# A change to a kernel

A Trainium2 kernel in Tile for eight cores. Each change is traced through the code before it is run; then its result is given, and at the end why.

## The inputs

From the reference program:

~~~python
kernel_name = 'mk_metaformer_d2_conv_nhwc256_r4_7118b2'
~~~

The reference program's inputs, by name, type and shape, before any split over the cores:

~~~text
x: bfloat16 [8, 56, 56, 64]
L0_conv_qkv_w: bfloat16 [192, 64]
L0_conv_qkv_b: bfloat16 [192]
L0_conv_lepe_w: bfloat16 [64, 1, 3, 3]
L0_conv_lepe_b: bfloat16 [64]
L0_conv_out_w: bfloat16 [64, 64]
L0_conv_out_b: bfloat16 [64]
L0_ffn_router_w: bfloat16 [8, 64]
L0_ffn_w1: bfloat16 [8, 64, 64]
L0_ffn_b1: bfloat16 [8, 64]
L0_ffn_w2: bfloat16 [8, 64, 64]
L0_ffn_b2: bfloat16 [8, 64]
L1_conv_kernel: bfloat16 [3, 3, 64, 64]
L1_ffn_gate_w: bfloat16 [64, 8]
L1_ffn_gate_b: bfloat16 [8]
L1_ffn_W1: bfloat16 [8, 64, 128]
L1_ffn_b1: bfloat16 [8, 128]
L1_ffn_W2: bfloat16 [8, 128, 64]
L1_ffn_b2: bfloat16 [8, 64]
~~~

## The kernel

This version passes the check below.

~~~python
import numpy as np
from contextlib import ExitStack
from concourse import mybir
import concourse.bass as bass
F32 = mybir.dt.float32
BF = mybir.dt.bfloat16
F16 = mybir.dt.float16
U32 = mybir.dt.uint32
ALU = mybir.AluOpType
AF = mybir.ActivationFunctionType
AX = mybir.AxisListType
P, T, C = 112, 28, 64
NR = 49
HP = 58
GT = 448
def input_shard_spec():
    return {"x": (("core_a", "core_b", "hbm"), None, None, None)}
def _consts():
    ident = np.eye(128, dtype=np.float16)
    hm = np.zeros((64, 4), np.float32)
    ee = np.zeros((64, 4, 128), np.float32)
    pool = np.zeros((P, 7), np.float16)
    for h in range(8):
        hm[h * 8:(h + 1) * 8, h % 4] = 0.125
        ee[h * 8:(h + 1) * 8, h // 2, (h % 2) * 64:(h % 2) * 64 + 64] = 1.0
    for p in range(P):
        pool[p, (p % 56) // 8] = 1.0
    sel = np.zeros((128, 12, 128), np.float16)
    for u in range(4):
        sel[2 * u, u, :64] = 1.0
        sel[2 * u + 1, u, 64:] = 1.0
    for u in range(8):
        sel[u, 4 + u, :] = 1.0
    cen = (np.eye(64) - np.ones((64, 64)) / 64).astype(np.float16)
    return ident, hm, ee, cen, pool, sel
def kernel(tc, ins, outs):
    nc = tc.nc
    out = outs[0]
    V, S, G, PE, SP = nc.vector, nc.scalar, nc.gpsimd, nc.tensor, nc.sync
    ident_n, hm_n, ee_n, cen_n, pool_n, sel_n = _consts()
    c_ident = nc.inline_tensor(ident_n, name="c_ident")
    c_hm = nc.inline_tensor(hm_n, name="c_hm")
    c_ee = nc.inline_tensor(ee_n, name="c_ee")
    c_pool = nc.inline_tensor(pool_n, name="c_pool")
    c_sel = nc.inline_tensor(sel_n, name="c_sel")
    c_cen = nc.inline_tensor(cen_n, name="c_cen")
    NOSYNC = mybir.DependencyInfo(mybir.DependencyClass.NoSync, mybir.DependencyReason.DATA)
    def after(a, b):
        tc.add_manual_dep(a.ins, b.ins.name, NOSYNC, reason="order")
    with ExitStack() as st:
        cp = st.enter_context(tc.sbuf_pool(name="cp", bufs=1))
        def load(shape, dt, src, name, eng=SP):
            t = cp.tile(shape, dt, name=name)
            eng.dma_start(out=t[:], in_=src)
            return t
        x = cp.tile([P, T, C], BF, name="x_bf")
        xsrc = ins["x"][:, :, :, :].flatten().rearrange("(t p c) -> p t c", p=P, t=T)
        for g in range(4):
            (SP, S)[g % 2].dma_start(out=x[:, g * 7:g * 7 + 7, :], in_=xsrc[:, g * 7:g * 7 + 7, :])
        wqkv = load([64, 3, 64], BF, ins["L0_conv_qkv_w"][:, :].rearrange("(w o) c -> o w c", o=64), "wqkv")
        ident = load([128, 128], F16, c_ident[:, :], "ident", S)
        wqT_b = cp.tile([65, 3, 64], BF, name="wqT_b")
        SP.dma_start(out=wqT_b[64:65, :, :], in_=ins["L0_conv_qkv_b"][:].rearrange("(o w c) -> o w c", o=1, w=3))
        poolm = load([P, 7], F16, c_pool[:, :], "poolm")
        hm = load([64, 4], F32, c_hm[:, :], "hm")
        bq = load([64, 2], BF, ins["L0_conv_qkv_b"][0:128].rearrange("(w o) -> o w", o=64), "bq")
        ee32 = load([64, 4, 128], F32, c_ee[:, :, :], "ee32")
        wo = load([64, 64], BF, ins["L0_conv_out_w"][:, :], "wo")
        lw = load([64, 9], BF, ins["L0_conv_lepe_w"][:, :, :, :].rearrange("c a h w -> c (a h w)"), "lw")
        lb = load([64, 1], BF, ins["L0_conv_lepe_b"][:].rearrange("(c o) -> c o", o=1), "lb")
        ob = load([64, 1], BF, ins["L0_conv_out_b"][:].rearrange("(c o) -> c o", o=1), "ob")
        cen = load([64, 64], F16, c_cen[:, :], "cen")
        sel = load([128, 12, 128], F16, c_sel[:, :, :], "sel")
        rw = load([8, 64], BF, ins["L0_ffn_router_w"][:, :], "rw")
        w1a = cp.tile([65, 8, 64], BF, name="w1a")
        SP.dma_start(out=w1a[0:64], in_=ins["L0_ffn_w1"][:, :, :].rearrange("e i o -> i e o"))
        SP.dma_start(out=w1a[64:65], in_=ins["L0_ffn_b1"][:, :].rearrange("(a e) o -> a e o", a=1))
        w2a = load([128, 4, 64], BF, ins["L0_ffn_w2"][:, :, :].rearrange("(p two) h d -> (two h) p d", two=2), "w2a")
        b2a = load([8, 64], BF, ins["L0_ffn_b2"][:, :], "b2a")
        kw = load([64, 9, 64], BF, ins["L1_conv_kernel"][:, :, :, :].rearrange("a b i o -> i (a b) o"), "kw")
        gw = cp.tile([65, 8], BF, name="gw")
        SP.dma_start(out=gw[0:64], in_=ins["L1_ffn_gate_w"][:, :])
        SP.dma_start(out=gw[64:65], in_=ins["L1_ffn_gate_b"][:].rearrange("(o e) -> o e", o=1))
        w1b = cp.tile([65, 8, 128], BF, name="w1b")
        SP.dma_start(out=w1b[0:64], in_=ins["L1_ffn_W1"][:, :, :].rearrange("e i o -> i e o"))
        SP.dma_start(out=w1b[64:65], in_=ins["L1_ffn_b1"][:, :].rearrange("(a e) o -> a e o", a=1))
        w2b = load([128, 8, 64], BF, ins["L1_ffn_W2"][:, :, :].rearrange("e h d -> h e d"), "w2b")
        b2b = load([8, 64], BF, ins["L1_ffn_b2"][:, :], "b2b")
        def h16(src, shape, name, eng=G):
            t = cp.tile(shape, F16, name=name)
            eng.tensor_copy(t[:], src[:])
            return t
        mhalf = cp.tile([128, T], F32, name="mhalf")
        G.memset(mhalf[:], -0.5)
        phalf = cp.tile([64, 2], F32, name="phalf")
        G.memset(phalf[:], 0.5)
        wqkv_h = h16(wqkv, [64, 3, 64], "wqkv_h", V)
        wqT = cp.tile([65, 3, 64], F16, name="wqT")
        wqTf = cp.tile([65, 2, 64], F32, name="wqTf")
        bdiag = cp.tile([128, 4, 128], BF, name="bdiag")
        nb3 = cp.tile([128, 4], F32, name="nb3")
        vT = cp.tile([128, HP * HP], F16, name="vT")
        V.memset(vT[64:128], 0.0)
        vTs = vT[:].rearrange("c (h w) -> c h w", w=HP)
        zT = cp.tile([128, HP * HP], F16, name="zT")
        V.memset(zT[64:128], 0.0)
        zTs = zT[:].rearrange("c (h w) -> c h w", w=HP)
        kT = cp.tile([64, NR * 64], F16, name="kT")
        qm = cp.tile([64, NR, 4, 64], F16, name="qm")
        va = cp.tile([64, NR, 4, 17], F16, name="va")
        idx = cp.tile([NR, 8], U32, name="idx")
        xR = cp.tile([65, NR, 64], F16, name="xR")
        V.memset(xR[64:65], 1.0)
        V.memset(va[:, :, :, 16:17], 1.0)
        def rstd_(var, eps, pool, n):
            rs = pool.tile([P, n], F32, name="rs")
            G.tensor_scalar(rs[:], var, 1.0 / C, eps, ALU.mult, ALU.add)
            G.tensor_tensor(out=rs[:], in0=rs[:], in1=mhalf[0:P, 0:n], op=ALU.pow)
            return rs
        with tc.psum_pool(name="ps1", bufs=1) as ps, tc.sbuf_pool(name="lnp", bufs=1) as lnp:
            def ptw(shape, dt=F16):
                return ps.tile(shape, dt, name="ptw", bufs=2)
            def pqt(shape, dt=F32):
                return ps.tile(shape, dt, name="pq", bufs=3)
            pxr = ps.tile([64, NR], F32, name="pxr")
            xn = lnp.tile([P, T, C], F16, name="xn")
            xr = lnp.tile([65, NR], F32, name="xr")
            G.memset(xr[64:65, :], 64.0)
            def ln1(g):
                sl = slice(g * 7, g * 7 + 7)
                sm = lnp.tile([P, 7], F32, name="sm", bufs=2)
                xc = lnp.tile([P, 7, C], F32, name="xc", bufs=2)
                sq = lnp.tile([P, 7, C], F32, name="sq", bufs=2)
                vr = lnp.tile([P, 7], F32, name="vr", bufs=2)
                V.tensor_reduce(sm[:], x[:, sl, :], AX.X, ALU.add)
                V.tensor_scalar(sm[:], sm[:], 1.0 / C, None, ALU.mult)
                V.tensor_tensor(out=xc[:], in0=x[:, sl, :], in1=sm[:].unsqueeze(2).broadcast_to([P, 7, C]), op=ALU.subtract)
                S.activation(sq[:], xc[:], AF.Square)
                V.tensor_reduce(vr[:], sq[:], AX.X, ALU.add)
                rs = rstd_(vr[:], 1e-6, lnp, 7)
                V.tensor_tensor(out=xn[:, sl, :], in0=xc[:], in1=rs[:].unsqueeze(2).broadcast_to([P, 7, C]), op=ALU.mult)
            for g in range(4):
                ln1(g)
                if g == 0:
                    for w in range(3):
                        pt = ptw([64, 64])
                        PE.transpose(pt[:], wqkv_h[:, w, :], ident[0:64, 0:64])
                        S.copy(wqT[0:64, w, :], pt[:])
                    V.tensor_copy(wqT[64:65], wqT_b[64:65])
                    V.tensor_copy(wqTf[:], wqT[:, 0:2, :])
                if g == 1:
                    wsq = lnp.tile([64, 2, 64], F32, name="wsq")
                    V.tensor_tensor(out=wsq[:], in0=wqkv[:, 0:2, :], in1=wqkv[:, 0:2, :], op=ALU.mult)
                    qx = lnp.tile([64, 2], F32, name="qx")
                    V.tensor_reduce(qx[:], wsq[:], AX.X, ALU.add)
                    G.tensor_tensor(out=qx[:], in0=qx[:], in1=phalf[:], op=ALU.pow)
                    bn = lnp.tile([64, 2], F32, name="bn")
                    V.tensor_scalar(bn[:], bq[:], -1.0, None, ALU.mult)
                    V.tensor_tensor(out=bn[:], in0=bn[:], in1=bq[:], op=ALU.max)
                    V.tensor_scalar(qx[:], qx[:], 8.05, None, ALU.mult)
                    V.tensor_tensor(out=qx[:], in0=qx[:], in1=bn[:], op=ALU.add)
                    qp = lnp.tile([64, 1], F32, name="qp")
                    V.tensor_tensor(out=qp[:], in0=qx[:, 0:1], in1=qx[:, 1:2], op=ALU.mult)
                    V.tensor_scalar(qp[:], qp[:], 0.2525, 1e-6, ALU.mult, ALU.add)
                    pB = ptw([128, 4], F32)
                    for p in range(4):
                        PE.matmul(pB[:, p:p + 1], ee32[:, p, :], qp[:])
                    bb = lnp.tile([128, 4], BF, name="bb")
                    V.tensor_copy(bb[:], pB[:])
                    V.tensor_scalar(nb3[:], bb[:], -3.0000015, None, ALU.mult)
                    bbf = lnp.tile([128, 4], F32, name="bbf")
                    V.tensor_copy(bbf[:], bb[:])
                    for p in range(4):
                        V.tensor_scalar(bdiag[:, p, :], ident[:], bbf[:, p:p + 1], None, ALU.mult)
            for t in range(T):
                hr = t // 4
                PE.matmul(pxr[:, hr * 7:hr * 7 + 7], xn[:, t, :], poolm[:], start=(t % 4 == 0), stop=(t % 4 == 3))
            V.tensor_copy(xr[0:64], pxr[:])
            qr = lnp.tile([64, 2, NR], F32, name="qr")
            for w in range(2):
                pr = ptw([64, NR], F32)
                PE.matmul(pr[:], wqTf[:, w, :], xr[:])
                V.tensor_scalar(qr[:, w, :], pr[:], 1.0 / 64, None, ALU.mult)
            pa = ptw([NR, NR], F32)
            PE.matmul(pa[:], qr[:, 0, :], qr[:, 1, :])
            ar = lnp.tile([NR, NR], F32, name="ar")
            V.tensor_copy(ar[:], pa[:])
            am = lnp.tile([NR, 8], F32, name="am")
            V.max(am[:], ar[:])
            V.max_index(idx[:], am[:], ar[:])
            ev = [0]
            def evac(dst, src, sc=None):
                ev[0] += 1
                if ev[0] % 2:
                    S.activation(dst, src, AF.Copy, scale=1.0 if sc is None else sc)
                elif sc is None:
                    V.tensor_copy(dst, src)
                else:
                    V.tensor_scalar(dst, src, sc, None, ALU.mult)
            for hr in range(7):
                rs_ = slice(hr * 7, hr * 7 + 7)
                pt = ps.tile([64, 4, P], F16, name="ptp", bufs=2)
                for j in range(4):
                    PE.transpose(pt[:, j, :], xn[:, hr * 4 + j, :], ident[0:P, 0:P])
                evac(xR[0:64, rs_, :].rearrange("c wr (hp wp) -> c hp wr wp", wp=8),
                     pt[:].rearrange("c t p -> c (t p)").rearrange("c (hp wr wp) -> c hp wr wp", hp=8, wp=8))
                reg = xR[:, rs_, :]
                pq = pqt([64, GT])
                PE.matmul(pq[:], wqT[:, 1, :], reg)
                evac(kT[:, hr * GT:(hr + 1) * GT], pq[:])
                pv = pqt([64, 7, 64])
                for wr in range(7):
                    PE.matmul(pv[:, wr, :], reg[:, wr], wqT[:, 2, :])
                evac(va[:, rs_, :, 0:16], pv[:].rearrange("q r (p c) -> q r p c", c=16))
                if hr == 0:
                    pq = pqt([64, GT])
                    PE.matmul(pq[:], wqT[:, 0, :], reg)
                    for h in range(4):
                        evac(qm[:, rs_, h, :], pq[:].rearrange("c (r q) -> c r q", q=64), hm[:, h:h + 1])
        cwTs = [cp.tile([128, GT], F16, name="cwT%d" % i) for i in range(4)]
        cwn = [0]
        wo_h = cp.tile([64, 64], F16, name="wo_h")
        wo_p = cp.tile([64, 2, 4, 8], F16, name="wo_p")
        rw_h = cp.tile([8, 64], F16, name="rw_h")
        lw_f = cp.tile([64, 9], F32, name="lw_f")
        lb_h = cp.tile([64, 1], F16, name="lb_h")
        identb = cp.tile([128, 128], BF, name="identb")
        woT = cp.tile([64, 64], F16, name="woT")
        woTp = cp.tile([32, 2, 64], F16, name="woTp")
        rwT = cp.tile([64, 8], F16, name="rwT")
        at = cp.tile([128, 9, 64], F16, name="at")
        bcol = cp.tile([64, 1], F32, name="bcol")
        w1a_h = cp.tile([128, 8, 64], F16, name="w1a_h")
        w2a_h = cp.tile([128, 4, 64], F16, name="w2a_h")
        b2a_h = cp.tile([8, 64], F16, name="b2a_h")
        gw_h = cp.tile([65, 8], F16, name="gw_h")
        kb = cp.tile([128, 9, 64], F16, name="kb")
        w1b_h = cp.tile([128, 8, 128], F16, name="w1b_h")
        w2b_h = cp.tile([128, 8, 64], F16, name="w2b_h")
        b2b_h = cp.tile([8, 64], F16, name="b2b_h")
        def setup():
            G.tensor_copy(wo_h[:], wo[:])
            G.tensor_copy(wo_p[:], wo[:].rearrange("o (p two d) -> o two p d", two=2, d=8))
            G.tensor_copy(rw_h[:], rw[:])
            for t in cwTs:
                G.memset(t[:], 0.0)
                yield 1
            G.memset(at[64:128], 0.0)
            G.memset(kb[64:128], 0.0)
            yield 1
            G.tensor_copy(lw_f[:], lw[:])
            G.tensor_copy(lb_h[:], lb[:])
            G.tensor_copy(identb[:], ident[:])
            for ts_ in (vTs, zTs):
                G.memset(ts_[0:64, 0:1, :], 0.0)
                G.memset(ts_[0:64, HP - 1:HP, :], 0.0)
                G.memset(ts_[0:64, :, 0:1], 0.0)
                G.memset(ts_[0:64, :, HP - 1:HP], 0.0)
            yield 2
            pt = pss.tile([64, 256], F16, name="pst", bufs=2)
            PE.transpose(pt[:, 0:64], wo_h[:], ident[0:64, 0:64])
            for par in range(2):
                PE.transpose(pt[0:32, 64 + 64 * par:128 + 64 * par], wo_p[:, par].rearrange("o p d -> o (p d)"), ident[0:64, 0:64])
            PE.transpose(pt[:, 192:200], rw_h[:], ident[0:8, 0:8])
            yield 2
            S.copy(woT[:], pt[:, 0:64])
            S.copy(woTp[:], pt[0:32, 64:192].rearrange("c (a o) -> c a o", a=2))
            S.copy(rwT[:], pt[:, 192:200])
            pb = pss.tile([64, 1], F32, name="pst", bufs=2)
            PE.matmul(pb[:], woT[:], lb_h[:])
            yield 2
            V.tensor_tensor(out=bcol[:], in0=pb[:], in1=ob[:], op=ALU.add)
            for k in range(9):
                G.tensor_scalar(at[0:64, k, :], woT[:], lw_f[:, k:k + 1], None, ALU.mult)
            yield 1
            for t in yTa + yTb:
                G.memset(t[64:128], 0.0)
                G.memset(t[64:65], 1.0)
                yield 2
            G.memset(w1a_h[64:128], 0.0)
            G.tensor_copy(w1a_h[0:65], w1a[:])
            yield 2
            G.tensor_copy(w2a_h[:], w2a[:])
            G.tensor_copy(b2a_h[:], b2a[:])
            G.tensor_copy(gw_h[:], gw[:])
            yield 4
            G.tensor_scalar(kb[0:64], kw[:], 0.0, 2.0, ALU.is_ge, ALU.mult)
            yield 4
            G.tensor_scalar(kb[0:64], kb[0:64], -1.0, None, ALU.add)
            yield 4
            G.memset(w1b_h[64:128], 0.0)
            yield 4
            G.tensor_copy(w1b_h[0:65], w1b[:])
            yield 4
            G.tensor_copy(w2b_h[:], w2b[:])
            G.tensor_copy(b2b_h[:], b2b[:])
        xo = cp.tile([P, 7, 4, C], BF, name="xo")
        yTa, yTb = [], []
        for i in range(6):
            ta = cp.tile([128, GT], F16, name="yT%d" % i)
            (yTa, yTb)[i % 2].append(ta)
        pss = st.enter_context(tc.psum_pool(name="pss", bufs=1))
        aw = st.enter_context(tc.sbuf_pool(name="aw", bufs=2))
        pw = st.enter_context(tc.sbuf_pool(name="pw", bufs=2))
        dr = st.enter_context(tc.tile_pool(name="dr", bufs=2, space=bass.MemoryType.DRAM))
        NU = 98
        lock, late, got = [], [], [None]
        tail = []
        kgs, vgs, U, pog, aTg, x1g, x2g, x3g, cwA, cwB, xfg = ({} for _ in range(11))
        def stQ(g):
            rs_ = slice(g * 7, g * 7 + 7)
            pq = pss.tile([64, GT], F32, name="pst", bufs=2)
            PE.matmul(pq[:], wqT[:, 0, :], xR[:, rs_, :])
            yield 2
            src = pq[:].rearrange("c (r q) -> c r q", q=64)
            for h in range(4):
                S.activation(qm[:, rs_, h, :], src, AF.Copy, scale=hm[:, h:h + 1])
                yield 1
        def stV(g):
            pq = pss.tile([64, GT], F32, name="pst", bufs=2)
            PE.matmul(pq[:], wqT[:, 2, :], xR[:, g * 7:g * 7 + 7, :].rearrange("c wr (hp wp) -> c hp wr wp", wp=8))
            yield 2
            S.copy(vTs[0:64, 1 + 8 * g:9 + 8 * g, 1:57], pq[:].rearrange("c (h w) -> c h w", w=56))
        def gather(r):
            kg = aw.tile([64, 4, 64], F16, name="kg", bufs=5)
            vg = aw.tile([128, 2, 4, 17], F16, name="vg", bufs=8)
            late = []
            for i in range(4):
                Q = S if r < 1 and i >= 2 else SP
                rv = Q.value_load(idx[r:r + 1, i:i + 1], min_val=0, max_val=NR - 1)
                Q.dma_start(out=kg[:, i, :], in_=kT[:, bass.ds(rv * 64, 64)])
                def vl(Q=Q, rv=rv, i=i):
                    Q.dma_start(out=vg[(i % 2) * 64:(i % 2) * 64 + 64, i // 2, :, :], in_=va[:, bass.ds(rv, 1), :, :])
                if r < 1:
                    late.append(vl)
                else:
                    vl()
            for f in late:
                f()
            kgs[r], vgs[r] = kg, vg
        def scores(u):
            r, b = divmod(u, 2)
            d = {"sp": pss.tile([128, 2, 256], F32, name="sp", bufs=4)}
            if u >= 14:
                PE.matmul(d["sp"][:], bdiag[:, 0, :], bdiag[:], start=True, stop=True, skip_group_check=True)
            for j in range(2):
                PE.matmul(d["sp"][:, j, :], qm[b * 32:b * 32 + 32, r, 2 * j:2 * j + 2, :], kgs[r][b * 32:b * 32 + 32],
                          start=(j == 0), stop=True, skip_group_check=True)
            d["mk"] = aw.tile([128, 2, 32], F32, name="mk", bufs=5)
            d["nm"] = aw.tile([128, 2], F32, name="nm", bufs=5)
            d["nm2"] = aw.tile([128, 2], F32, name="nm2", bufs=5)
            d["et"] = aw.tile([128, 2], F32, name="et", bufs=4)
            d["e"] = aw.tile([128, 2, 256], F32, name="e", bufs=6)
            U[u] = d
        def mx(u, it):
            for j in range(2):
                V.max(U[u]["mk"][:, j, it * 8:it * 8 + 8], U[u]["sp"][:, j, :])
        def sgn(u, it):
            d = U[u]
            sg = aw.tile([128, 2, 256], BF, name="sg", bufs=6)
            for j in range(2):
                S.activation(sg[:, j, :], d["sp"][:, j, :], AF.Sign, bias=d["mk"][:, j, it * 8 + 7:it * 8 + 8], scale=-1.0)
            d["sg"] = sg
        def acc(u):
            d = U[u]
            sg = d["sg"]
            for j in range(2):
                PE.matmul(d["sp"][:, j, :], bdiag[:, 2 * (u % 2) + j, :], sg[:, j, :], start=False, stop=True, skip_group_check=True)
        lastexp = [None]
        def first(u):
            d = U[u]
            mx(u, 0)
            V.tensor_scalar(d["nm"][:], d["mk"][:, :, 0], -1.0, None, ALU.mult)
            G.tensor_tensor(out=d["nm2"][:], in0=d["nm"][:], in1=nb3[:, 2 * (u % 2):2 * (u % 2) + 2], op=ALU.add)
            for j in range(2):
                S.activation(d["e"][:, j, :], d["sp"][:, j, :], AF.Exp, bias=d["nm"][:, j:j + 1])
            sgn(u, 0)
        def last(u):
            d = U[u]
            mx(u, 3)
            V.tensor_tensor(out=d["et"][:], in0=d["mk"][:, :, 31], in1=d["nm2"][:], op=ALU.add)
        def eexp(u):
            lastexp[0] = S.activation(U[u]["et"][:], U[u]["et"][:], AF.Exp)
        def mask(u, j):
            d = U[u]
            if j == 0:
                d["mm"] = aw.tile([128, 2, 256], F16, name="mm")
                d["pp"] = aw.tile([128, 2, 256], F16, name="pp", bufs=5)
            G.tensor_scalar(d["mm"][:, j, :], d["e"][:, j, :], d["et"][:, j:j + 1], None, ALU.is_ge)
            G.tensor_tensor(out=d["pp"][:, j, :], in0=d["mm"][:, j, :], in1=d["e"][:, j, :], op=ALU.mult)
        R = {}
        done = []
        def ptr(r):
            pT = pss.tile([128, 2, 4, 128], F16, name="pT")
            for p in range(4):
                for hf in range(2):
                    PE.transpose(pT[:, hf, p, :], U[2 * r + p // 2]["pp"][:, p % 2, hf * 128:hf * 128 + 128], ident[:])
            U.pop(2 * r)
            U.pop(2 * r + 1)
            R[r] = [pT]
        def pcopy(r):
            pTs = aw.tile([128, 2, 4, 128], F16, name="pTs")
            V.tensor_copy(pTs[:], R[r][0][:])
            R[r].append(pTs)
        def pvm(r):
            g, k = divmod(r, 7)
            if k == 0:
                pog[g] = pw.tile([128, 7, 4, 17], F32, name="po")
            pv = pss.tile([128, 4, 17], F32, name="pT")
            for p in range(4):
                for hf in range(2):
                    PE.matmul(pv[:, p, :], R[r][1][:, hf, p, :], vgs[r][:, hf, p, :], start=(hf == 0), stop=(hf == 1))
            R[r].append(pv)
        def pvc(r):
            g, k = divmod(r, 7)
            V.tensor_copy(pog[g][:, k], R[r][2][:])
            if k == 6:
                done.append(g)
            R.pop(r)
        def norm(g):
            po = pog[g]
            rec = pw.tile([128, 7, 4, 1], F32, name="rec", bufs=1)
            V.reciprocal(rec[:], po[:, :, :, 16:17])
            o = pw.tile([128, 7, 4, 8], F16, name="o")
            for par in range(2):
                sl = slice(par * 64, par * 64 + 64)
                V.tensor_tensor(out=o[sl], in0=po[sl, :, :, par * 8:par * 8 + 8],
                                in1=rec[sl].broadcast_to([64, 7, 4, 8]), op=ALU.mult)
            oT = pss.tile([32, 7, 2, 64], F16, name="pst", bufs=2)
            for k in range(7):
                PE.transpose(oT[:, k].rearrange("c a q -> c (a q)"), o[:, k].rearrange("q p d -> q (p d)"), ident[:])
            yield 2
            aT = pw.tile([32, 7, 2, 64], F16, name="aT")
            S.copy(aT[:], oT[:])
            aTg[g] = aT
        nb = {"pst": 2, "sp": 4}
        def alt(on):
            return "sp" if late and on else "pst"
        def ln_tok(xT_, eps, src, tag="pst"):
            pc = pss.tile([P, 4, C], F32, name=tag, bufs=nb[tag])
            for j in range(4):
                PE.matmul(pc[:, j, :], xT_[:, j * P:(j + 1) * P], cen[:])
            yield 2
            cc_ = pw.tile([P, 4, C], F32, name="cc_")
            V.tensor_copy(cc_[:], pc[:])
            sq = pw.tile([P, 4, C], F32, name="sq")
            S.activation(sq[:], cc_[:], AF.Square)
            yield 2
            vr = pw.tile([P, 4], F32, name="vr")
            V.tensor_reduce(vr[:], sq[:], AX.X, ALU.add)
            rs = rstd_(vr[:], eps, pw, 4)
            yield 3
            V.tensor_tensor(out=src[:], in0=cc_[:], in1=rs[:].unsqueeze(2).broadcast_to([P, 4, C]), op=ALU.mult)
        def transp4(src, dst, n=C, tag="pst"):
            pt = pss.tile([n, 4, P], F16, name=tag, bufs=nb[tag])
            for j in range(4):
                PE.transpose(pt[:, j, :], src[:, j, :], ident[0:P, 0:P])
            yield 2
            S.copy(dst, pt[:].rearrange("c t p -> c (t p)"))
        def warm():
            f = pss.tile([128, GT], F32, name="sp", bufs=4)
            for _ in range(8):
                PE.matmul(f[:], w1b_h[:, 0, :], w2b_h[:, 0:7, :], start=True, stop=True)
        def take():
            while len(lock) >= (2 if late else 1):
                yield 1
            nm = "pacc" if "pacc" not in lock else "pT"
            lock.append(nm)
            got[0] = nm
        def router(yT_, kk, rhs, renorm, res, tag="pst"):
            pl = pss.tile([P, 4, 8], F32, name=tag, bufs=nb[tag])
            for j in range(4):
                PE.matmul(pl[:, j, :], yT_[0:kk, j * P:(j + 1) * P], rhs)
            sh = [P, 4, 8]
            def tl(name, shape=sh, dt=F32):
                return pw.tile(shape, dt, name=name)
            lg, e1, e2, l2, ex = tl("lg"), tl("e1"), tl("e2"), tl("l2"), tl("ex")
            m1, z, p1, p2, d2 = (tl(n, [P, 4]) for n in ("m1", "z", "p1", "p2", "d2"))
            cw = tl("cw", sh, F16)
            def bc(a):
                return a[:].unsqueeze(2).broadcast_to(sh)
            yield 3
            V.tensor_copy(lg[:], pl[:])
            V.tensor_reduce(m1[:], lg[:], AX.X, ALU.max)
            V.tensor_tensor(out=ex[:], in0=lg[:], in1=bc(m1), op=ALU.subtract)
            V.tensor_scalar(e1[:], ex[:], 0.0, None, ALU.is_ge)
            if tail:
                S.activation(ex[:], ex[:], AF.Tanh, scale=0.5)
                V.tensor_scalar(l2[:], ex[:], -1.0, 1.0, ALU.mult, ALU.add)
                V.reciprocal(l2[:], l2[:])
                V.scalar_tensor_tensor(out=ex[:], in0=ex[:], scalar=1.0, in1=l2[:], op0=ALU.add, op1=ALU.mult)
            else:
                S.activation(ex[:], ex[:], AF.Exp)
            yield 2
            V.scalar_tensor_tensor(out=l2[:], in0=e1[:], scalar=-2.0, in1=ex[:], op0=ALU.mult, op1=ALU.add)
            V.tensor_reduce(z[:], ex[:], AX.X, ALU.add)
            V.tensor_reduce(d2[:], l2[:], AX.X, ALU.max)
            V.reciprocal(p1[:], z[:])
            V.tensor_tensor(out=e2[:], in0=l2[:], in1=bc(d2), op=ALU.is_equal)
            if renorm:
                V.scalar_tensor_tensor(out=z[:], in0=d2[:], scalar=1.0, in1=p1[:], op0=ALU.add, op1=ALU.mult)
                yield 1
                V.tensor_tensor(out=p2[:], in0=d2[:], in1=p1[:], op=ALU.mult)
                V.tensor_scalar(z[:], z[:], 1e-12, None, ALU.max)
                V.reciprocal(z[:], z[:])
                V.tensor_tensor(out=p1[:], in0=p1[:], in1=z[:], op=ALU.mult)
                V.tensor_tensor(out=p2[:], in0=p2[:], in1=z[:], op=ALU.mult)
            else:
                V.tensor_tensor(out=p2[:], in0=d2[:], in1=p1[:], op=ALU.mult)
            yield 1
            V.tensor_tensor(out=e1[:], in0=e1[:], in1=bc(p1), op=ALU.mult)
            V.tensor_tensor(out=e2[:], in0=e2[:], in1=bc(p2), op=ALU.mult)
            V.tensor_tensor(out=cw[:], in0=e1[:], in1=e2[:], op=ALU.add)
            cwT = cwTs[cwn[0] % 4]
            cwn[0] += 1
            yield from transp4(cw, cwT[0:8, :], 8, tag)
            cd = None
            if not tail:
                cd = dr.tile([8, GT], F16, name="cd", bufs=4)
                SP.dma_start(out=cd[:], in_=cwT[0:8, :])
            res.append((cwT, cd))
        def stA(g):
            yield from take()
            bank = got[0]
            px = pss.tile([64, GT], F32, name=bank)
            for k in range(9):
                PE.matmul(px[:], at[:, k, :], vTs[:, 8 * g + k // 3:8 * g + k // 3 + 8, k % 3:k % 3 + 56],
                          start=(k == 0), stop=False, skip_group_check=True)
                if k % 2 == 1:
                    yield 1
            for j in range(4):
                PE.matmul(px[:, j * P:(j + 1) * P], x[:, 4 * g + j, :], identb[0:P, 0:P], start=False, stop=False, skip_group_check=True)
            while g not in done:
                yield 1
            yield from norm(g)
            for par in range(2):
                PE.matmul(px[:], woTp[:, par, :], aTg[g][:, :, par, :].rearrange("c wr (hp wp) -> c hp wr wp", wp=8),
                          start=False, stop=(par == 1), skip_group_check=True)
            yield 2
            x1 = pw.tile([64, GT], F16, name="x1", bufs=2)
            S.activation(x1[:], px[:], AF.Identity, bias=bcol[:])
            lock.remove(bank)
            y = pw.tile([P, 4, C], F16, name="yA")
            yield from ln_tok(x1, 1e-5, y)
            yT = yTa[g % 3]
            yield from transp4(y, yT[0:64, :])
            res = []
            rt = router(yT, 64, rwT[:], True, res)
            yield from (both(rt, ahead(("B", g), "sg", 6, stB(g))) if tail else rt)
            cwT, cd = res[0]
            cb = None
            if cd is not None:
                cb = pw.tile([128, 4, GT], F16, name="cbA", bufs=1)
                for two in range(2):
                    SP.dma_start(out=cb[two * 64:two * 64 + 64],
                                in_=cd[:].rearrange("(u two) n -> two u n", two=2)[two].unsqueeze(0).broadcast_to([64, 4, GT]))
            xs = pw.tile([64, GT], F16, name="xs", bufs=2)
            G.tensor_tensor(out=xs[:], in0=x1[:], in1=yT[0:64, :], op=ALU.add)
            x1g[g], cwA[g] = xs, (cwT, cb)
        def window(stages):
            seq = []
            for mk_ in stages:
                d = mk_()
                seq += [(d, u) for u in range(d["nu"])]
            n = len(seq)
            ph, hT, hs = {}, {}, {}
            for i in range(n + 3):
                if i == 2:
                    yield from take()
                    d = seq[0][0]
                    d["bank"] = got[0]
                    d["pa"] = pss.tile([64, GT], F32, name=d["bank"])
                    for q in range(3):
                        PE.matmul(d["pa"][:], d["w2"][:, q, :], d["yT"][:], start=True, stop=True)
                if i < n:
                    d, u = seq[i]
                    ph[i] = pss.tile([128, GT], F32, name="pst", bufs=2)
                    PE.matmul(ph[i][:], d["w1"](u), d["yT"][:])
                v = i - 1
                if 0 <= v < n:
                    hT[v] = pw.tile([128, GT], F16, name="hT", bufs=4)
                    S.activation(hT[v][:], ph[v][:], AF.Gelu)
                v = i - 3
                if 0 <= v:
                    d, u = seq[v]
                    if u == 0:
                        if "pa" not in d:
                            yield from take()
                            d["bank"] = got[0]
                            d["pa"] = pss.tile([64, GT], F32, name=d["bank"])
                        PE.matmul(d["pa"][:], d["b2"][:], d["cwT"][0:8, :], start=True, stop=False)
                    hs[v] = pw.tile([128, GT], F16, name="hs", bufs=3)
                    V.tensor_tensor(out=hs[v][:], in0=hT[v][:], in1=d["cb"][:, u, :], op=ALU.mult)
                    PE.matmul(d["pa"][:], d["w2"][:, u, :], hs[v][:], start=False, stop=(u == d["nu"] - 1))
                    if u == d["nu"] - 1:
                        V.tensor_tensor(out=d["dst"][:], in0=d["pa"][:], in1=d["resid"], op=ALU.add)
                        lock.remove(d["bank"])
                yield 1
        fin, zdone, pre = set(), set(), {}
        def gel(tag, cap, w1, yT, nu, hT, used):
            for u in range(nu):
                while len(hT) - used[0] >= cap:
                    yield 1
                p = pss.tile([128, GT], F32, name="sp", bufs=4)
                PE.matmul(p[:], w1(u), yT[:])
                t = (pw if tag == "hT" else aw).tile([128, GT], F16, name=tag, bufs=cap)
                after(S.activation(t[:], p[:], AF.Gelu), lastexp[0])
                hT[u] = t
                yield 1
        def ahead(key, tag, cap, mk_):
            d = mk_()
            hT, used = {}, [0]
            pre[key] = dict(hT=hT, used=used, gen=gel(tag, cap, d["w1"], d["yT"], d["nu"], hT, used))
            return pre[key]["gen"]
        def both(main, side):
            for n in main:
                for _ in range(2):
                    next(side, None)
                yield n
        def wtail(key, mk_):
            while key not in pre or key[1] not in (cwA if key[0] == "B" else cwB):
                yield 1
            yield from take()
            bank = got[0]
            d = mk_()
            d.update(pre.pop(key))
            pa = pss.tile([64, GT], F32, name=bank)
            PE.matmul(pa[:], d["b2"][:], d["cwT"][0:8, :], start=True, stop=False)
            for u in range(d["nu"]):
                while u not in d["hT"] or (u + 1 < d["nu"] and u + 1 not in d["hT"]):
                    next(d["gen"])
                if d["cb"] is None:
                    cbp = pss.tile([128, GT], F32, name="sp", bufs=4)
                    PE.matmul(cbp[:], sel[:, (0 if d["nu"] == 4 else 4) + u, :], d["cwT"][:])
                    cbu = cbp[:]
                else:
                    cbu = d["cb"][:, u, :]
                hs = pw.tile([128, GT], F16, name="hs", bufs=3)
                V.tensor_tensor(out=hs[:], in0=d["hT"][u][:], in1=cbu, op=ALU.mult)
                d["used"][0] += 1
                PE.matmul(pa[:], d["w2"][:, u, :], hs[:], start=False, stop=(u == d["nu"] - 1))
                next(d["gen"], None)
                yield 1
            V.tensor_tensor(out=d["dst"][:], in0=pa[:], in1=d["resid"], op=ALU.add)
            lock.remove(bank)
            fin.add(key)
        def wait(key):
            while key not in fin:
                yield 1
        def stB(g):
            def f():
                d = dict(nu=4, w1=lambda u: w1a_h[:, 2 * u:2 * u + 2, :], w2=w2a_h, b2=b2a_h, yT=yTa[g % 3])
                if g not in cwA:
                    return d
                x2g[g] = pw.tile([64, GT], F16, name="x2", bufs=4)
                return dict(d, cwT=cwA[g][0], cb=cwA[g][1], resid=x1g[g][:], dst=x2g[g])
            return f
        def stD(g):
            def f():
                d = dict(nu=8, w1=lambda u: w1b_h[:, u, :], w2=w2b_h, b2=b2b_h, yT=yTb[g % 3])
                if g not in cwB:
                    return d
                xfg[g] = pw.tile([64, GT], F16, name="xf")
                return dict(d, cwT=cwB[g][0], cb=cwB[g][1], resid=x3g[g][:], dst=xfg[g])
            return f
        def stE(g):
            pt = pss.tile([P, 4, C], F16, name="pst", bufs=2)
            xv = xfg[g][:].rearrange("c (p j) -> c j p", j=4)
            for j in range(4):
                PE.transpose(pt[:, j, :], xv[:, j, :], ident[0:64, 0:64])
            yield 2
            V.tensor_copy(xo[:, g], pt[:])
        def stB2(g):
            z = pw.tile([P, 4, C], F16, name="yB")
            yield from ln_tok(x2g[g], 1e-6, z, alt(True))
            yield from transp4(z, zTs[0:64, 1 + 8 * g:9 + 8 * g, 1:57], C, alt(True))
            zdone.add(g)
        def stC(g):
            yield from take()
            bank = got[0]
            px = pss.tile([64, GT], F32, name=bank)
            for k in range(9):
                while k == 6 and g < 6 and g + 1 not in zdone:
                    yield 1
                PE.matmul(px[:], kb[:, k, :], zTs[:, 8 * g + k // 3:8 * g + k // 3 + 8, k % 3:k % 3 + 56],
                          start=(k == 0), stop=False)
                if k % 2 == 1:
                    yield 1
            PE.matmul(px[:], ident[0:64, 0:64], x2g[g][:], start=False, stop=True)
            yield 2
            x3 = pw.tile([64, GT], F16, name="x3", bufs=3)
            S.copy(x3[:], px[:])
            lock.remove(bank)
            y = pw.tile([P, 4, C], F16, name="yC")
            ev_ = g % 2 == 0
            yield from ln_tok(x3, 1e-5, y, alt(ev_))
            yT = yTb[g % 3]
            yield from transp4(y, yT[0:64, :], C, alt(ev_))
            res = []
            rt = router(yT, 65, gw_h[:], False, res, alt(ev_))
            yield from (both(rt, ahead(("D", g), "sg" if g == 6 else "e", 6, stD(g))) if tail else rt)
            cwT, cd = res[0]
            cb = None
            if cd is not None:
                cb = pw.tile([128, 8, GT], F16, name="cbB", bufs=1)
                SP.dma_start(out=cb[:], in_=cd[:].unsqueeze(0).broadcast_to([128, 8, GT]))
            x3g[g], cwB[g] = x3, (cwT, cb)
        def run(*gens):
            for gn in gens:
                yield from gn
        LA = 4
        active, wins = [], []
        def pump():
            for ent in list(active):
                ent[1] -= 1
                while ent[1] <= 0:
                    n = next(ent[0], None)
                    if n is None:
                        active.remove(ent)
                        break
                    ent[1] = n
        def wpump(n):
            for _ in range(n):
                if wins and next(wins[0], None) is None:
                    wins.pop(0)
        with tc.manual_schedule():
            for r in range(LA):
                gather(r)
            scores(0)
            for s in range(NU + 7):
                g, k = divmod(s, 14)
                if s == NU + 2:
                    tail.append(1)
                if s == NU + 6:
                    late.append(1)
                if s % 2 == 0 and s // 2 + LA < NR:
                    gather(s // 2 + LA)
                ok = lambda u: 0 <= u < NU
                if s == 0:
                    active.append([setup(), 1])
                if s == 8:
                    active.append([stV(0), 1])
                if k == 9 and g < 6:
                    active.append([run(stQ(g + 1), stV(g + 1)), 1])
                if k == 1 and 2 <= g < 7:
                    wins.append(window([stB(g - 2)] + ([stD(g - 4)] if g >= 4 else [])))
                if (k == 5 and 1 <= g < 7) or s == NU - 1:
                    active.append([stA(g - 1 if s < NU - 1 else 6), 1])
                if k == 2 and 2 <= g < 7:
                    active.append([run(stB2(g - 2), *([stE(g - 4)] if g >= 4 else []), *([stC(g - 3)] if g >= 3 else [])), 1])
                odd = s % 2
                rr = (s - 6) // 2 if not odd else (s - 7) // 2
                okr = 0 <= rr < NR
                if ok(s - 4):
                    mask(s - 4, 0)
                if ok(s):
                    first(s)
                if ok(s - 3):
                    last(s - 3)
                    eexp(s - 3)
                if ok(s + 1):
                    scores(s + 1)
                pump()
                wpump(3)
                if ok(s):
                    acc(s)
                if not odd and 0 <= rr - 1 < NR:
                    pvc(rr - 1)
                if okr and odd:
                    pcopy(rr)
                pump()
                if ok(s - 4):
                    mask(s - 4, 1)
                if ok(s - 2):
                    mx(s - 2, 2)
                    sgn(s - 2, 2)
                    acc(s - 2)
                if okr and not odd:
                    ptr(rr)
                pump()
                wpump(5)
                if ok(s - 1):
                    mx(s - 1, 1)
                    sgn(s - 1, 1)
                    acc(s - 1)
                if okr and odd:
                    pvm(rr)
                pump()
                wpump(99)
        pieces = [(0, 4), (4, 6), (6, 7)]
        evs = [cp.tile([P, 8, b - a, 4 * C], BF, name="ev%d" % a) for a, b in pieces]
        ov = out[:, :, :, :].rearrange("b h w c -> b (h w c)").rearrange("b (g p f) -> b p g f", g=7, p=P)
        def bcast(i):
            a, b = pieces[i]
            ev = evs[i]
            with tc.collective(replica_groups=[list(range(8))], shared_outs=[ev[:]], sems=1) as cc:
                (recv,) = cc.sems
                cc.remote_dma_broadcast_einops(ev[:].rearrange("p r g f -> p r (g f)"),
                                               xo[:, a:b].rearrange("p g j c -> p (g j c)"),
                                               remote_sem=recv, repeat="R p f -> S p R f")
                cc.wait_inc(recv, 16, acquire=[ev[:]])
        def outs_(i, engs):
            a, b = pieces[i]
            for r in range(8):
                engs[r % len(engs)].dma_start(out=ov[r, :, a:b], in_=evs[i][:, r])
        def drain(*gens):
            gens = list(gens)
            while gens:
                for gn in list(gens):
                    if next(gn, None) is None:
                        gens.remove(gn)
        def send(i):
            bcast(i)
            yield 1
        with ExitStack():
            ahead(("B", 5), "hT", 4, stB(5))
            d3 = ahead(("D", 3), "e", 6, stD(3))
            rest = [gn for gn, _ in active]
            drain(*rest, d3, run(wtail(("B", 5), stB(5)), wtail(("D", 3), stD(3)), stE(3)),
                  run(wait(("B", 5)), stB2(5), stC(4)),
                  run(wtail(("B", 6), stB(6)), send(0), stB2(6)), run(wait(("B", 6)), wtail(("D", 4), stD(4)), stE(4)),
                  run(wait(("B", 6)), stC(5)), run(wait(("D", 4)), stC(6)),
                  run(wtail(("D", 5), stD(5)), stE(5), send(1)), run(wtail(("D", 6), stD(6)), stE(6)))
        outs_(0, [SP])
        bcast(2)
        outs_(1, [SP])
        outs_(2, [S, SP])
~~~

## The check

Each version is built for the chip and then run in the instruction-level simulator with its race detector on. The run must end, and the outputs must be finite and agree with the reference within bounds. A version can fail by a data race, a semaphore race, a deadlock, NaN or inf, wrong values, a read of memory that it has not written, or a refusal by the build. The simulator fills memory that was never written with NaN and refuses most reads of bytes that still belong to an earlier tile. Tile gives a tile its slot at its first write; tiles of one tag take their slots in the order in which the code first writes them, while other ready work may be reordered; a deadlock over slots is found when the kernel is built. The race detector takes semaphore waits and drains, with what follows from them, as order. Queue order serves between TensorE's matmuls and transposes, except in the row-tile case below; on another engine it does not order a compute instruction's write after an earlier compute instruction's read, whatever the distance. It also counts as data races, when nothing orders them, two engines on one PSUM bank and 32-partition quadrant, reads included; two matmuls from different row tiles of one tiling mode into one bank and quadrant; and two Pool instructions in which different Q7 cores both read or both write the same 16 partitions, the cores being counted from each operand's start partition. A wait on an engine's compute instruction covers its earlier compute instructions. Most reads of SBUF or PSUM bytes last written under another tensor's name are refused, padding included.

## Change 1, to the kernel above

~~~diff
--- before.py
+++ after.py
@@ -672,10 +672,12 @@
             V.tensor_copy(xo[:, g], pt[:])
         def stB2(g):
             z = pw.tile([P, 4, C], F16, name="yB")
-            yield from ln_tok(x2g[g], 1e-6, z, alt(True))
-            yield from transp4(z, zTs[0:64, 1 + 8 * g:9 + 8 * g, 1:57], C, alt(True))
+            yield from ln_tok(x2g[g], 1e-6, z)
+            yield from transp4(z, zTs[0:64, 1 + 8 * g:9 + 8 * g, 1:57])
             zdone.add(g)
         def stC(g):
+            while g not in zdone:
+                yield 1
             yield from take()
             bank = got[0]
             px = pss.tile([64, GT], F32, name=bank)
@@ -691,6 +693,7 @@
             x3 = pw.tile([64, GT], F16, name="x3", bufs=3)
             S.copy(x3[:], px[:])
             lock.remove(bank)
+            fin.add(("X", g))
             y = pw.tile([P, 4, C], F16, name="yC")
             ev_ = g % 2 == 0
             yield from ln_tok(x3, 1e-5, y, alt(ev_))
@@ -818,8 +821,8 @@
             rest = [gn for gn, _ in active]
             drain(*rest, d3, run(wtail(("B", 5), stB(5)), wtail(("D", 3), stD(3)), stE(3)),
                   run(wait(("B", 5)), stB2(5), stC(4)),
-                  run(wtail(("B", 6), stB(6)), send(0), stB2(6)), run(wait(("B", 6)), wtail(("D", 4), stD(4)), stE(4)),
-                  run(wait(("B", 6)), stC(5)), run(wait(("D", 4)), stC(6)),
+                  run(wtail(("B", 6), stB(6)), send(0), stB2(6)), run(wait(("B", 6)), stC(5)), run(wait(("B", 6)), stC(6)),
+                  run(wait(("X", 6)), wtail(("D", 4), stD(4)), stE(4)),
                   run(wtail(("D", 5), stD(5)), stE(5), send(1)), run(wtail(("D", 6), stD(6)), stE(6)))
         outs_(0, [SP])
         bcast(2)
~~~

### Trace

1. The hunks.
- `stB2`: `ln_tok` and `transp4` lose `alt(True)`, so once `late` is set their PSUM tiles move from tag "sp" (4 slots) to "pst" (2 slots).
- `stC` head: adds a Python wait until `g in zdone`.
- `stC` after `lock.remove(bank)`: adds `fin.add(("X", g))`.
- Drain list: `stC(5)` and `stC(6)` now both wait only for ("B", 6). `wtail(("D", 4))` moves behind ("X", 6), which touches the order of tags "e" and "sp" and the lock names.

2. `stB2`. The default tag is "pst" with `nb["pst"]` = 2, and the defaults keep shape [64, 4, P] F16 (896 bytes per partition, within a bank). Each pst tile is read by the copy issued after one yield. No new operand. Closes.

3. Does the new `zdone` wait spin for ever? `stC(0)` is appended at g=3 inside `run(stB2(1), stC(0))`, and `stB2(0)` was appended a group earlier. `stC(4)` follows `stB2(5)`, while `stB2(4)` sits in `rest`. `stB2(6)` is in the B6 run, which needs a lock only during `wtail`. `stC(5)` holds one lock from B6's end and stops at k == 6 until 6 is in `zdone`; `stB2(6)` takes no lock. Closes.

4. `drain` advances every generator once per round, whatever number it yields. Count from Z, the round in which `zdone.add(6)` runs. `stC(5)` stands at k=6 and goes on in Z: k=6,7 in Z, k=8 and identity in Z+1, x3 and `ln_tok` in Z+2, more of it in Z+3 and Z+4, `transp4` in Z+5. At Z+6 `router` starts, and `both` advances the D5 `gel` by two tiles per round.
`stC(6)` starts at Z: k=0,1 in Z, 2,3 in Z+1, 4,5 in Z+2, 6,7 in Z+3, 8 in Z+4, x3 and ("X", 6) in Z+5. The D4 run comes later in the list, so `wtail(("D", 4))` begins in Z+5, with both locks free by then.

5. D4's state at that time: `stC(4)` ran `both(rt, ahead(("D",4), "e", 6, ...))`. Its router yields four times, which offers eight side steps, so the cap of 6 leaves D4 t0 to t5 in all six "e" slots, none consumed. `stC(4)` began when `stB2(5)` ended and B6 waits for a lock held by D3 or `stC(4)`, so it has finished or nearly finished at Z; a later finish would only delay D4 further.

6. Can D5, which also uses "e" with 6 slots, run into D4's unread tiles? The cap counts `len(hT) - used[0]` per generator, so D5 is not held back by D4's tiles. Code order:
- Z+5: D4 u=0: cbp0 (tag "sp", as `cd` is None once `tail` is set), multiply reads t0; then D4 p6, t6 takes t0's slot.
- Z+6: D5 p0, t0 and p1, t1; then D4 u=1: cbp1, multiply reads t1; then D4 p7, t7.
- Z+7: D5 p2, t2 and p3, t3; then D4 u=2: cbp2, multiply reads t2.

7. Slots. D5 t0 gets D4 t1's slot after the u=1 multiply, which can run, as cbp1 still finds an "sp" slot beside D5 p0 and p1. D5 t1 then needs D4 t2's slot, freed only by `V.tensor_tensor(out=hs[:], in0=d["hT"][u][:], in1=cbu, ...)` for u=2. That needs cbp2. Before cbp2 in tag "sp" come D5 p1, D4 p7, D5 p2 and D5 p3. Each is freed only by its Gelu into an "e" tile: D5 t1, D4 t7, D5 t2, D5 t3. Tiles of one tag are first written in code order, so D4 t7 stands behind D5 t1. Four "sp" tiles thus wait for "e" slots, while cbp2 waits for an "sp" slot. The cycle is D5 t1 → multiply u=2 → cbp2 → sp slot → Gelu into D5 t1.

8. Could reordering free it? Other ready work may move, but none of these four Gelus is ready, and cbp2 cannot pass earlier "sp" tiles. Other e slots hold D4 t3 to t6, read only by u=3 to 6, and D5 t0, whose reader is D5's own later `wtail`. Nothing opens the cycle. In the code before, D4 started at ("B", 6), before `stB2(6)` and the rest of `stC(5)`, which gave its eight units a head start over D5.

9. Remaining place: lock names. `take` picks "pacc" or "pT", at most two held, each removed by the same generator; it adds no further fault.

10. The ranking has one fault: a slot cycle between "e" and "sp" that follows from the code order and that the build should detect before any simulated value exists. An error in the round count would have to move D5 at least two rounds later to avoid it. Forecast: deadlock found at build.

Verdict before the run: it deadlocks (chance of passing: 7 in 100).

### Result

The version deadlocked.

~~~text
concourse.bass_interp.DeadlockException: Deadlock detected!
Tile e_10079 (needed by I-10080, InstActivation from kernel.py::607) is waiting for a slot of tag 'e' (without tag= or offset=, a tile's tag is its name) of pool 'aw' (bufs=6); all of that tag's slots are held by e_10054, e_10075, e_9951, e_9955, e_9971, e_9975.
Tile sp_10115 (needed by I-10116, InstMatmult from kernel.py::634) is waiting for a slot of tag 'sp' (without tag= or offset=, a tile's tag is its name) of pool 'pss' (bufs=4); all of that tag's slots are held by sp_10077, sp_10090, sp_10102, sp_10106.
If the tiles on a line above must be live at the same time, raise bufs= for their tag or give some of them another tag.
Core 0, ins I-10093, InstActivation from kernel.py::607 deadlocked waiting for instruction I-10080, InstActivation from kernel.py::607 to start in instruction I-10093
Core 0, ins I-10105, InstActivation from kernel.py::607 deadlocked waiting for instruction I-10093, InstActivation from kernel.py::607 to start in instruction I-10105
Core 0, ins I-10118, InstTensorTensor from kernel.py::639 deadlocked waiting for instruction I-10116, InstMatmult from kernel.py::634 to complete in instruction I-10118
Core 0, ins I-10119, InstMatmult from kernel.py::641 deadlocked waiting for instruction I-10118, InstTensorTensor from kernel.py::639 to complete in instruction I-10119
Core 0, ins I-10127, InstMatmult from kernel.py::605 deadlocked waiting for instruction I-10116, InstMatmult from kernel.py::634 to start in instruction I-10127
Core 0, ins I-10129, InstActivation from kernel.py::607 deadlocked waiting for instruction I-10127, InstMatmult from kernel.py::605 to complete in instruction I-10129
Core 0, ins I-10129, InstActivation from kernel.py::607 deadlocked waiting for instruction I-10116, InstMatmult from kernel.py::634 to start in instruction I-10129
Core 0, ins I-10131, InstMatmult from kernel.py::605
~~~

## Trying a fix

Steps 6 and 7 found this: e_10079 is D5's second Gelu output, sp_10115 is D4's cbp2, and sp_10077, sp_10090, sp_10102 and sp_10106 hold the four products. D5 needs slots apart from D4's; "hT" is idle once B5 ends, whereas D6 takes "sg".

~~~diff
--- before.py
+++ after.py
@@ -702,5 +702,6 @@
             res = []
             rt = router(yT, 65, gw_h[:], False, res, alt(ev_))
-            yield from (both(rt, ahead(("D", g), "sg" if g == 6 else "e", 6, stD(g))) if tail else rt)
+            tag, cap = {5: ("hT", 4), 6: ("sg", 6)}.get(g, ("e", 6))
+            yield from (both(rt, ahead(("D", g), tag, cap, stD(g))) if tail else rt)
             cwT, cd = res[0]
             cb = None
~~~

D4 alone then uses "e", D5 four "hT" slots and D6 "sg". The cap keeps each within its slots, and every product in "sp" can be evacuated before cbp2. With cap 4, `wtail` still finds unit u + 1, so it cannot spin. The space is unchanged. What remains is a fault hidden behind this one, such as a third live "pst" tile; counting rounds after Z gives at most two. A pass is expected. Chance of passing: 85 in 100.

The patched version passed the check.

The run confirms that keeping D5 out of D4's tag, in "hT" with a cap of 4 once B5 is done with that tag, is enough to build and pass; the patched version was not run on a chip. The patch cures the fault for the check and keeps the early `stC(6)` and D4's place behind ("X", 6). What it gives up is lookahead: with cap 4, D5's tiles made ahead of its `wtail` fall from six to four. The pass does not test the forecast's count of at most two "pst" tiles.

## Why change 1 failed

The deciding rule is the check's: tiles of one tag are first written in code order, while `while len(hT) - used[0] >= cap:` bounds one generator only. Before the change D4's run stood ahead of `stC(5)` and waited for ("B", 6) and `cwB[4]`, which is filled in round Z. D4's last tile, t7, was thus issued in Z+1, before D5's first in Z+6.

On a chip. The build stops while the instructions are being ordered, so no program exists and nothing reaches a chip.

The trace in hindsight. Steps 6 and 7 decided it and hold. Recounted: `router` without renorm yields four times, so eight side steps exceed the cap of 6; `zdone` at Z puts `stC(5)`'s router at Z+6 and ("X", 6) at Z+5. The patched version keeps that order of rounds and passes with D5 in another tag.

Steps 3 and 8 each say something false, without bearing on the verdict. Step 3 says that `stB2(4)` sits in `rest`. It is appended at s = 86, its yields add up to nine pumps and each s has four, so it ends in the main loop. 4 is thus in `zdone` before `drain` begins, and `stC(4)` does not spin on the new wait. Step 8 says that in the code before D4 started at ("B", 6), before `stB2(6)`. `wtail` also waits for `key[1]` in `cwB`, and `stC(4)` fills that only in round Z, the round in which `stB2(6)` ends. The head start over D5 was six rounds, enough for t6 and t7 to be issued before D5's first tile.

Step 5's claim that `stC(4)` "has finished or nearly finished at Z" rested on a loose argument about locks, but it holds. D3 gives its lock back one round before `stC(4)` does, B6 takes it in that round, and the rounds from there bring `stC(4)`'s end and `zdone.add(6)` into the same round.

To carry over. When a change delays a consumer of tiles computed ahead, check which other generator fills the same tag meanwhile, because a per-generator cap does not bound their sum. Then write out the code order of first writes across both tags, and see whether the consumer's own scratch tile queues behind the blocked producers.
